# Separate DRAM table and index list for the upper-tile end rows

A Trainium2 kernel in raw Bass, reviewed for correctness before it was run.

## The reference

~~~python
import numpy as np
import jax
import jax.numpy as jnp
def _softmax(x, axis=-1):
    return jax.nn.softmax(x, axis=axis)
def _gelu(x):
    return jax.nn.gelu(x, approximate=True)
def _silu(x):
    return jax.nn.silu(x)
def _sigmoid(x):
    return jax.nn.sigmoid(x)
def _layernorm(x, axis=-1, eps=1e-05):
    m = jnp.mean(x, axis=axis, keepdims=True)
    v = jnp.var(x, axis=axis, keepdims=True)
    return (x - m) / jnp.sqrt(v + eps)
def _scatter_add(tgt, idx, src, axis=0):
    return tgt.at[idx].add(src)
def _segment_sum(src, seg, n):
    return jax.ops.segment_sum(src, seg, n)
kernel_name = 'mk_audio_tower_d1_tok_audfeat256_r4_4c1b69'
def setup_inputs(seed: int=0):
    np.random.seed(seed)
    _w = jnp.asarray
    def _rec_inputs():
        import jax
        import jax.numpy as jnp
        _rk = jax.random.key(seed)
        x = jax.random.uniform(jax.random.fold_in(_rk, 1), (8, 4, 375), jnp.float32, 0.0, 0.999986)
        return x
    x = _rec_inputs()
    def _L0_tok_setup():
        import jax, jax.numpy as jnp
        import numpy as np
        T = 8
        key = jax.random.key(seed)
        ks = jax.random.split(key, 9)
        bs, dims, L, d = (16, 4, 512, 64)
        x = jax.random.uniform(ks[0], (bs, dims, L), dtype=jnp.float32)
        s_in = 1.0 / np.sqrt(dims)
        s_d = 1.0 / np.sqrt(d)
        W1 = jax.random.uniform(ks[1], (d, dims), minval=-s_in, maxval=s_in, dtype=jnp.float32)
        b1 = jax.random.uniform(ks[2], (d,), minval=-s_in, maxval=s_in, dtype=jnp.float32)
        W2 = jax.random.uniform(ks[3], (d, d), minval=-s_d, maxval=s_d, dtype=jnp.float32)
        b2 = jax.random.uniform(ks[4], (d,), minval=-s_d, maxval=s_d, dtype=jnp.float32)
        W3 = jax.random.uniform(ks[5], (d, dims), minval=-s_in, maxval=s_in, dtype=jnp.float32)
        b3 = jax.random.uniform(ks[6], (d,), minval=-s_in, maxval=s_in, dtype=jnp.float32)
        W4 = jax.random.uniform(ks[7], (d, d), minval=-s_d, maxval=s_d, dtype=jnp.float32)
        b4 = jax.random.uniform(ks[8], (d,), minval=-s_d, maxval=s_d, dtype=jnp.float32)
        return dict(x=x, W1=W1, b1=b1, W2=W2, b2=b2, W3=W3, b3=b3, W4=W4, b4=b4)
    _L0_tok_all = _L0_tok_setup()
    _L0_tok_in = {k: v for k, v in _L0_tok_all.items() if k in ('W1', 'b1', 'W2', 'b2', 'W3', 'b3', 'W4', 'b4')}
    del _L0_tok_all
    def _L0_attn_setup():
        import jax, jax.numpy as jnp
        import numpy as np
        H = 8
        key = jax.random.key(seed)
        ks = jax.random.split(key, 10)
        B, N, D, E = (1, 1024, 64, 16384)
        s = 0.02
        return {'x': jax.random.normal(ks[0], (B, N, D), jnp.float32), 'edge_index': jax.random.randint(ks[1], (2, E), 0, N, jnp.int32), 'edge_attr': jax.random.normal(ks[2], (E, 3), jnp.float32), 'Wq': jax.random.normal(ks[3], (D, D), jnp.float32) * s, 'bq': jnp.zeros((D,), jnp.float32), 'Wk': jax.random.normal(ks[4], (D, D), jnp.float32) * s, 'bk': jnp.zeros((D,), jnp.float32), 'Wv': jax.random.normal(ks[5], (D, D), jnp.float32) * s, 'bv': jnp.zeros((D,), jnp.float32), 'Wo': jax.random.normal(ks[6], (D, D), jnp.float32) * s, 'bo': jnp.zeros((D,), jnp.float32), 'We': jax.random.normal(ks[7], (3, H), jnp.float32) * s, 'be': jnp.zeros((H,), jnp.float32)}
    _L0_attn_all = _L0_attn_setup()
    _L0_attn_in = {k: v for k, v in _L0_attn_all.items() if k in ('edge_index', 'edge_attr', 'Wq', 'bq', 'Wk', 'bk', 'Wv', 'bv', 'Wo', 'bo', 'We', 'be')}
    del _L0_attn_all
    def _L0_ffn_setup():
        import jax, jax.numpy as jnp
        import numpy as np
        B, N, D = (16, 1024, 64)
        NUM_EXPERTS, TOP_K, HEADS = (4, 2, 4)
        N_EDGES = 262144
        LN_EPS = 1e-05
        def _layernorm(x, g, b):
            mu = x.mean(-1, keepdims=True)
            var = ((x - mu) ** 2).mean(-1, keepdims=True)
            return (x - mu) * jax.lax.rsqrt(var + LN_EPS) * g + b
        def _forward(x, edge_index, W_gat, att_src, att_dst, b_gat, ln_gamma, ln_beta, W1, b1, W2, b2):
            Bc, Nc, Dc = x.shape
            M = Bc * Nc
            x_flat = x.reshape(M, Dc)
            h = (x_flat @ W_gat).reshape(M, HEADS, NUM_EXPERTS)
            loops = jnp.arange(M, dtype=edge_index.dtype)
            src = jnp.concatenate([edge_index[0], loops])
            dst = jnp.concatenate([edge_index[1], loops])
            a_src = (h * att_src).sum(-1)
            a_dst = (h * att_dst).sum(-1)
            e = jax.nn.leaky_relu(a_src[src] + a_dst[dst], negative_slope=0.2)
            e_max = jax.ops.segment_max(e, dst, num_segments=M)
            ee = jnp.exp(e - e_max[dst])
            denom = jax.ops.segment_sum(ee, dst, num_segments=M)
            alpha = ee / (denom[dst] + 1e-16)
            msg = h[src] * alpha[:, :, None]
            agg = jax.ops.segment_sum(msg, dst, num_segments=M).reshape(M, HEADS * NUM_EXPERTS) + b_gat
            scores = _layernorm(agg, ln_gamma, ln_beta).reshape(M, HEADS, NUM_EXPERTS).mean(1)
            scores = scores.reshape(Bc, Nc, NUM_EXPERTS)
            topk_s, topk_i = jax.lax.top_k(scores, TOP_K)
            w = jax.nn.softmax(topk_s, axis=-1)
            out = jnp.zeros_like(x)
            for ei in range(NUM_EXPERTS):
                g = jnp.where(topk_i == ei, w, 0.0).sum(-1)
                hh = jax.nn.gelu(x @ W1[ei] + b1[ei], approximate=False)
                out = out + g[..., None] * (hh @ W2[ei] + b2[ei])
            return out
        key = jax.random.key(seed)
        ks = jax.random.split(key, 8)
        s = 0.05
        return {'x': jax.random.normal(ks[0], (B, N, D), jnp.float32), 'W_gat': jax.random.normal(ks[1], (D, HEADS * NUM_EXPERTS), jnp.float32) * s, 'att_src': jax.random.normal(ks[2], (HEADS, NUM_EXPERTS), jnp.float32) * s, 'att_dst': jax.random.normal(ks[3], (HEADS, NUM_EXPERTS), jnp.float32) * s, 'b_gat': jnp.zeros((HEADS * NUM_EXPERTS,), jnp.float32), 'ln_gamma': jnp.ones((HEADS * NUM_EXPERTS,), jnp.float32), 'ln_beta': jnp.zeros((HEADS * NUM_EXPERTS,), jnp.float32), 'W1': jax.random.normal(ks[4], (NUM_EXPERTS, D, 2 * D), jnp.float32) * s, 'b1': jnp.zeros((NUM_EXPERTS, 2 * D), jnp.float32), 'W2': jax.random.normal(ks[5], (NUM_EXPERTS, 2 * D, D), jnp.float32) * s, 'b2': jnp.zeros((NUM_EXPERTS, D), jnp.float32), 'edge_index': jax.random.randint(ks[6], (2, N_EDGES), 0, B * N, jnp.int32)}
    _L0_ffn_all = _L0_ffn_setup()
    _L0_ffn_in = {k: v for k, v in _L0_ffn_all.items() if k in ('W_gat', 'att_src', 'att_dst', 'b_gat', 'ln_gamma', 'ln_beta', 'W1', 'b1', 'W2', 'b2', 'edge_index')}
    del _L0_ffn_all
    return {'x': x, 'L0_tok_W1': _L0_tok_in['W1'], 'L0_tok_b1': _L0_tok_in['b1'], 'L0_tok_W2': _L0_tok_in['W2'], 'L0_tok_b2': _L0_tok_in['b2'], 'L0_tok_W3': _L0_tok_in['W3'], 'L0_tok_b3': _L0_tok_in['b3'], 'L0_tok_W4': _L0_tok_in['W4'], 'L0_tok_b4': _L0_tok_in['b4'], 'L0_attn_edge_index': _L0_attn_in['edge_index'], 'L0_attn_edge_attr': _L0_attn_in['edge_attr'], 'L0_attn_Wq': _L0_attn_in['Wq'], 'L0_attn_bq': _L0_attn_in['bq'], 'L0_attn_Wk': _L0_attn_in['Wk'], 'L0_attn_bk': _L0_attn_in['bk'], 'L0_attn_Wv': _L0_attn_in['Wv'], 'L0_attn_bv': _L0_attn_in['bv'], 'L0_attn_Wo': _L0_attn_in['Wo'], 'L0_attn_bo': _L0_attn_in['bo'], 'L0_attn_We': _L0_attn_in['We'], 'L0_attn_be': _L0_attn_in['be'], 'L0_ffn_W_gat': _L0_ffn_in['W_gat'], 'L0_ffn_att_src': _L0_ffn_in['att_src'], 'L0_ffn_att_dst': _L0_ffn_in['att_dst'], 'L0_ffn_b_gat': _L0_ffn_in['b_gat'], 'L0_ffn_ln_gamma': _L0_ffn_in['ln_gamma'], 'L0_ffn_ln_beta': _L0_ffn_in['ln_beta'], 'L0_ffn_W1': _L0_ffn_in['W1'], 'L0_ffn_b1': _L0_ffn_in['b1'], 'L0_ffn_W2': _L0_ffn_in['W2'], 'L0_ffn_b2': _L0_ffn_in['b2'], 'L0_ffn_edge_index': _L0_ffn_in['edge_index']}
def reference(x, L0_tok_W1, L0_tok_b1, L0_tok_W2, L0_tok_b2, L0_tok_W3, L0_tok_b3, L0_tok_W4, L0_tok_b4, L0_attn_edge_index, L0_attn_edge_attr, L0_attn_Wq, L0_attn_bq, L0_attn_Wk, L0_attn_bk, L0_attn_Wv, L0_attn_bv, L0_attn_Wo, L0_attn_bo, L0_attn_We, L0_attn_be, L0_ffn_W_gat, L0_ffn_att_src, L0_ffn_att_dst, L0_ffn_b_gat, L0_ffn_ln_gamma, L0_ffn_ln_beta, L0_ffn_W1, L0_ffn_b1, L0_ffn_W2, L0_ffn_b2, L0_ffn_edge_index):
    import jax
    import jax.numpy as jnp
    def _L0_tok_ref(x, W1, b1, W2, b2, W3, b3, W4, b4):
        import jax, jax.numpy as jnp
        import numpy as np
        T = 8
        a = jnp.einsum('bdl,od->blo', x, W1) + b1
        bs, L, d = a.shape
        zcol = jnp.zeros((bs, 1, d), a.dtype)
        shift_r = lambda v: jnp.concatenate([zcol, v[:, :-1]], axis=1)
        shift_l = lambda v: jnp.concatenate([v[:, 1:], zcol], axis=1)
        up = jnp.zeros_like(a)
        down = jnp.zeros_like(a)
        for _ in range(T):
            up = jax.nn.relu(a + shift_r(up) @ W2.T + b2)
            down = jax.nn.relu(a + shift_l(down) @ W2.T + b2)
        c = jnp.einsum('bdl,od->blo', x, W3) + b3
        miu = jax.nn.relu(c + (shift_r(up) @ W4.T + b4) + (shift_l(down) @ W4.T + b4))
        return miu
    def _L0_attn_ref(x, edge_index, edge_attr, Wq, bq, Wk, bk, Wv, bv, Wo, bo, We, be):
        import jax, jax.numpy as jnp
        import numpy as np
        H = 8
        B, N, D = x.shape
        hd = D // H
        q = (x @ Wq + bq).reshape(B, N, H, hd)
        k = (x @ Wk + bk).reshape(B, N, H, hd)
        v = (x @ Wv + bv).reshape(B, N, H, hd)
        scores = jnp.einsum('bihd,bjhd->bhij', q, k) / jnp.sqrt(jnp.asarray(hd, x.dtype))
        eb = edge_attr @ We + be
        edge_tgt = edge_index[1]
        col_bias = jnp.zeros((H, N), x.dtype).at[:, edge_tgt].set(eb.T)
        scores = scores + col_bias[None, :, None, :]
        attn = jax.nn.softmax(scores, axis=-1)
        out = jnp.einsum('bhij,bjhd->bihd', attn, v).reshape(B, N, D)
        return out @ Wo + bo
    def _L0_ffn_ref(x, W_gat, att_src, att_dst, b_gat, ln_gamma, ln_beta, W1, b1, W2, b2, edge_index):
        import jax, jax.numpy as jnp
        import numpy as np
        B, N, D = (16, 1024, 64)
        NUM_EXPERTS, TOP_K, HEADS = (4, 2, 4)
        N_EDGES = 262144
        LN_EPS = 1e-05
        def _layernorm(x, g, b):
            mu = x.mean(-1, keepdims=True)
            var = ((x - mu) ** 2).mean(-1, keepdims=True)
            return (x - mu) * jax.lax.rsqrt(var + LN_EPS) * g + b
        def _forward(x, edge_index, W_gat, att_src, att_dst, b_gat, ln_gamma, ln_beta, W1, b1, W2, b2):
            Bc, Nc, Dc = x.shape
            M = Bc * Nc
            x_flat = x.reshape(M, Dc)
            h = (x_flat @ W_gat).reshape(M, HEADS, NUM_EXPERTS)
            loops = jnp.arange(M, dtype=edge_index.dtype)
            src = jnp.concatenate([edge_index[0], loops])
            dst = jnp.concatenate([edge_index[1], loops])
            a_src = (h * att_src).sum(-1)
            a_dst = (h * att_dst).sum(-1)
            e = jax.nn.leaky_relu(a_src[src] + a_dst[dst], negative_slope=0.2)
            e_max = jax.ops.segment_max(e, dst, num_segments=M)
            ee = jnp.exp(e - e_max[dst])
            denom = jax.ops.segment_sum(ee, dst, num_segments=M)
            alpha = ee / (denom[dst] + 1e-16)
            msg = h[src] * alpha[:, :, None]
            agg = jax.ops.segment_sum(msg, dst, num_segments=M).reshape(M, HEADS * NUM_EXPERTS) + b_gat
            scores = _layernorm(agg, ln_gamma, ln_beta).reshape(M, HEADS, NUM_EXPERTS).mean(1)
            scores = scores.reshape(Bc, Nc, NUM_EXPERTS)
            topk_s, topk_i = jax.lax.top_k(scores, TOP_K)
            w = jax.nn.softmax(topk_s, axis=-1)
            out = jnp.zeros_like(x)
            for ei in range(NUM_EXPERTS):
                g = jnp.where(topk_i == ei, w, 0.0).sum(-1)
                hh = jax.nn.gelu(x @ W1[ei] + b1[ei], approximate=False)
                out = out + g[..., None] * (hh @ W2[ei] + b2[ei])
            return out
        return _forward(x, edge_index, W_gat, att_src, att_dst, b_gat, ln_gamma, ln_beta, W1, b1, W2, b2)
    h = _L0_tok_ref(x, L0_tok_W1, L0_tok_b1, L0_tok_W2, L0_tok_b2, L0_tok_W3, L0_tok_b3, L0_tok_W4, L0_tok_b4)
    h = h + _L0_attn_ref(_layernorm(h, axis=-1), L0_attn_edge_index, L0_attn_edge_attr, L0_attn_Wq, L0_attn_bq, L0_attn_Wk, L0_attn_bk, L0_attn_Wv, L0_attn_bv, L0_attn_Wo, L0_attn_bo, L0_attn_We, L0_attn_be)
    h = h + _L0_ffn_ref(_layernorm(h, axis=-1), L0_ffn_W_gat, L0_ffn_att_src, L0_ffn_att_dst, L0_ffn_b_gat, L0_ffn_ln_gamma, L0_ffn_ln_beta, L0_ffn_W1, L0_ffn_b1, L0_ffn_W2, L0_ffn_b2, L0_ffn_edge_index)
    return h
_drawn_inputs = setup_inputs
def setup_inputs(seed=0):
    import zlib
    import numpy as np
    out = dict(_drawn_inputs(seed))
    spreads = {'L0_attn_bq': (0.0, 2.0),
     'L0_attn_bk': (0.0, 2.0),
     'L0_attn_bv': (0.0, 0.1),
     'L0_attn_bo': (0.0, 0.1),
     'L0_attn_be': (0.0, 2.0),
     'L0_ffn_b_gat': (0.0, 0.1),
     'L0_ffn_ln_gamma': (1.0, 0.2),
     'L0_ffn_ln_beta': (0.0, 0.1),
     'L0_ffn_b1': (0.0, 0.1),
     'L0_ffn_b2': (0.0, 0.1)}
    factors = {'L0_attn_edge_attr': 26.344,
     'L0_attn_Wq': 8.0,
     'L0_attn_Wk': 8.0,
     'L0_attn_We': 8.0,
     'L0_ffn_att_src': 4.272,
     'L0_ffn_att_dst': 16.429}
    for name, (base, spread) in spreads.items():
        noise = np.random.default_rng([zlib.crc32(name.encode()), seed]).standard_normal(out[name].shape)
        drawn = base * np.exp(spread * noise) if base else spread * noise
        out[name] = jnp.asarray(drawn.astype(out[name].dtype))
    for name, factor in factors.items():
        out[name] = (out[name] * factor).astype(out[name].dtype)
    return out
~~~

## The kernel before

This version passed the check below.

Parts that the change does not touch are left out, as marked.

~~~python
from contextlib import ExitStack
import numpy as np
import concourse.bass as bass
from concourse import mybir
F32 = mybir.dt.float32
F16 = mybir.dt.float16
BF16 = mybir.dt.bfloat16
I32 = mybir.dt.int32
ALU = mybir.AluOpType
ACT = mybir.ActivationFunctionType
AX = mybir.AxisListType.X
MAX_ALL = bass.bass_isa.ReduceOp.max
B, DIN, L, D = 8, 4, 375, 64
STEPS = 8
H, HD = 8, 8
M = B * L
P = 125
KT = L // P
NT = M // P
GH, EX = 4, 4
GF = GH * EX
HID = 2 * D
E_ATT = 16384
JA = E_ATT // 128
E_GAT = 262144
JG = E_GAT // 128
LAST = M - 1
EPS = 1e-5
NEG = -1e30
MAGIC = 12582912.0
CAP = 104
OWN_PARTS, OWN_KEEP = 4, 40
RANKS = 8
SLOTS = 128 * RANKS
SRC_BITS, TILE_BITS = 12, 5
SKIP = float(P * SLOTS + 72000)
SPLIT, LONG = 80, 96
UPPER = 12
GROUP = 64
PART, KEEP = 128, 48
NPART = JG // PART
KEPT = NPART * KEEP
HOTS = KEPT // 16
ATTR_AT = 8
FEW = 72
NO_SLOT = float(L * 128)
RES = 2 * GH + GF
Q_PART = (0, 0, 1, 0, 2, 1)
K_PART = (0, 1, 0, 2, 0, 1)
BIAS_ROW = 8 * len(Q_PART)
MAX_ROW = BIAS_ROW + 3
MAX_PARTS = 2
ONES_ROW = 3 * H
def constants():
# ... lines 55 to 58 left out
    for h in range(H):
        pair, base = h // 2, 64 * (h % 2)
        for c, (qp, kp) in enumerate(zip(Q_PART, K_PART)):
            for d in range(HD):
                sel[h * HD + d, 0, qp, pair, base + c * HD + d] = 1
                sel[64 + h * HD + d, 1, kp, pair, base + c * HD + d] = 1
        for part in range(3):
            q_ones[base + BIAS_ROW + part] = 1
            ext[h * 3 + part, pair, base + BIAS_ROW + part] = 1
            if part < MAX_PARTS:
                ext[ONES_ROW, pair, base + MAX_ROW + part] = 1
    eye = np.eye(128, dtype=np.float32)
    lane = np.broadcast_to(np.arange(128, dtype=np.float32), (128, 128))
    iota = np.broadcast_to(np.arange(512, dtype=np.float32), (128, 512))
    fold = np.ascontiguousarray(np.tile(np.eye(32, dtype=np.float32), (4, 1))[:, :NT])
    scale = np.ones((128, 1), np.float32)
    scale[:64] = HD ** -0.5
    hot = np.broadcast_to(np.arange(128, dtype=np.float32)[None, :, None], (128, 128, 16))
    hot = np.ascontiguousarray(hot).astype(bf)
    lower = np.tril(np.ones((EX, EX), np.float32), -1)
    return {
        "c_sel": sel.astype(bf), "c_ext": ext.astype(bf), "c_q_ones": q_ones, "c_fold": fold,
        "c_eye": eye, "c_eyeb": eye.astype(bf), "c_iota": np.ascontiguousarray(iota),
        "c_scale": scale, "c_hot": hot,
        "c_part": RANKS * np.arange(128, dtype=np.float32)[:, None],
        "c_lower": np.ascontiguousarray(np.broadcast_to(lower.reshape(1, -1), (128, EX * EX))),
    }
def graph_transformer_block(nc, x, w_step, w_in, w_mix, w_c,
                            att_tgt, att_attr, w_qk, w_v, w_o, w_e,
                            w_gat, att_vec, w1, b2, w2, gat_src, gat_dst,
                            c_sel, c_ext, c_q_ones, c_fold, c_eye, c_eyeb, c_iota, c_scale, c_hot, c_part, c_lower,
                            out):
    ctx = ExitStack()
    with ctx:
        def sb(name, shape, dt=F32):
            return ctx.enter_context(nc.sbuf_tensor(name, shape, dt))
        def sem(name):
            return ctx.enter_context(nc.semaphore(name))
        exchange = nc.dram_tensor("exchange", (P * SLOTS, 1), F32, kind="Internal").ap()
        node_rows = nc.dram_tensor("node_rows", (M, GF + GH), F32, kind="Internal").ap()
        beyond_few = nc.dram_tensor("beyond_few", (128, 1), F32, kind="Internal").ap()
        last_edges = nc.dram_tensor("last_edges", (L * 128, 1), F32, kind="Internal").ap()
        edge_rows = nc.dram_tensor("edge_rows", (P * CAP, RES), F32, kind="Internal").ap()
        ps = ctx.enter_context(nc.psum_tensor("ps", [128, 8, 512], F32))
        wstep = sb("wstep", [128, 128])
        win = sb("win", [6, 128])
        wmix = sb("wmix", [128, D])
        wc = sb("wc", [7, D])
        wqk = sb("wqk", [D + 1, 128])
        wv = sb("wv", [D + 1, (HD + 1) * H])
        wo = sb("wo", [D + 1, D])
        wgat = sb("wgat", [D, GF])
        we = sb("we", [128, 4, H])
        vecs = sb("vecs", [128, 5, GF])
        w1s = sb("w1s", [D + 1, EX, HID])
        w2s = sb("w2s", [HID, EX, D])
        b2s = sb("b2s", [128, EX, D])
        sel = sb("sel", [128, 2, 3, 4, 128], BF16)
        ext = sb("ext", [ONES_ROW + 1, 4, 128], BF16)
        q_ones = sb("q_ones", [128, 1])
        fold = sb("fold", [128, NT])
        kbias = sb("kbias", [128, 4, L], BF16)
        eye = sb("eye", [128, 128])
        eyeb = sb("eyeb", [128, 128], BF16)
        iota = sb("iota", [128, 512])
        qk_scale = sb("qk_scale", [128, 1])
        hot = sb("hot", [128, 128, 16], BF16)
        part = sb("part", [128, 1])
        lower = sb("lower", [128, EX * EX])
        tok_x = sb("tok_x", [128, B, L])
# ... lines 129 to 131 left out
        big = sb("big", [128, 8, JG])
        def view(first, at, shape, dt=F32):
            n = int(np.prod(shape))
            flat = big[:, first:8, :].rearrange("p a b -> p (a b)")
            flat = flat[:, at:at + n] if dt is F32 else flat[:, at:at + n // 2].bitcast(dt)
            names = "abcd"[:len(shape)]
# ... lines 138 to 161 left out
        tgt = sb("tgt", [128, JA])
        tgt_i = sb("tgt_i", [128, JA], I32)
        more_i = sb("more_i", [1, 1], I32)
        more_row = sb("more_row", [1, 128])
        more_top = sb("more_top", [1, 1])
        last = sb("last", [128, KT, 128])
        lastf = sb("lastf", [128, 2, KT])
        last_i = sb("last_i", [128, KT], I32)
        attr = sb("attr", [128, KT, 3])
        bias = sb("bias", [128, KT, H])
        bparts = sb("bparts", [128, KT, H, 3], BF16)
        biasT = sb("biasT", [ONES_ROW + 1, L], BF16)
        src_i = big[:, 0, :].bitcast(I32)
        dst_i = big[:, 1, :].bitcast(I32)
        f_tile, f_own, f_key, f_real, f_tmp = (big[:, k, :] for k in range(2, 7))
        kept = big[:, 7, 0:KEPT]
        kept_i, low_i, code_i = (big[:, k, 0:KEPT].bitcast(I32) for k in (0, 1, 2))
        no_count, kept_real = big[:, 3, 0:KEPT], big[:, 5, 0:KEPT]
        own_h = sb("own_h", [128, KEPT + 32], BF16)
        tile_h = sb("tile_h", [128, KEPT + 32], BF16)
        hot_own = sb("hot_own", [128, 2, 128, 16], BF16)
        hot_tile = sb("hot_tile", [128, 2, 32, 16], BF16)
        lane_list = sb("lane_list", [128, CAP])
        lane_int = sb("lane_int", [128, CAP], I32)
        lane_tmp = sb("lane_tmp", [128, 4, CAP])
        slot_i = sb("slot_i", [128, CAP], I32)
        own_tab = sb("own_tab", [128, SLOTS])
        own_list = sb("own_list", [128, CAP])
        own_int = sb("own_int", [128, CAP], I32)
        own_tmp_i = sb("own_tmp_i", [128, 2, CAP], I32)
        src_idx = sb("src_idx", [128, CAP], I32)
        seg = sb("seg", [128, CAP])
        keep = sb("keep", [128, CAP])
        member = sb("member", [128, CAP, NT])
        at_least = tok_x[:, :, :].rearrange("p a b -> p (a b)")[:, 0:NT * CAP].rearrange("p (t c) -> p t c", t=NT)
        spare = member[:, :, :].rearrange("p a b -> p (a b)")
        tgt_key, tgt_list, tgt_val, tgt_slot, tgt_new = (spare[:, k * JA:(k + 1) * JA] for k in range(5))
        tgt_no, tgt_j, tgt_slot_i = (spare[:, k * JA:(k + 1) * JA].bitcast(I32) for k in range(5, 8))
        endf = sb("endf", [128, 2, NT])
        end_idx = sb("end_idx", [128, NT], I32)
        has_real = sb("has_real", [128, NT])
        flags = sb("flags", [128, 5])
        clamped = sb("clamped", [128, NT])
        clampT = sb("clampT", [128, 128])
        got = state[:, :, :].rearrange("p a b -> p (a b)")[:, 0:CAP * (GF + GH)].rearrange(
            "p (c f) -> p c f", f=GF + GH)
        msg = view(7, 0, [CAP, GF])
        adst_e = sb("adst_e", [128, CAP, GH])
        score = sb("score", [128, CAP, GH])
        run_max = sb("run_max", [128, CAP, GH])
        expo = sb("expo", [128, 2, CAP, GH])
        tab = sb("tab", [128, NT, GF + GH])
        adst = sb("adst", [128, NT, GH])
        gprod = sb("gprod", [128, NT, GF])
        sums = sb("sums", [128, NT])
        lastrow = sb("lastrow", [128, GF + GH])
        ends = sb("ends", [128, NT, RES])
        st_max = sb("st_max", [128, NT, GH])
        st_den = sb("st_den", [128, NT, GH])
        st_num = sb("st_num", [128, NT, GF])
        s1, s2, s3, s4 = (sb(f"s{k}", [128, NT, GH]) for k in range(1, 5))
        acc = view(3, CAP * NT, [NT, RES])
        raw_i = sb("raw_i", [128, 2, GROUP], I32)
        over_i = sb("over_i", [1, 2], I32)
        flag_row = sb("flag_row", [1, 2])
        wts = sb("wts", [128, 3, NT, GH])
        gnum = sb("gnum", [128, NT, GF])
        gsq = sb("gsq", [128, NT, GF])
        own_row = sb("own_row", [128, 1])
        gate = sb("gate", [128, NT, EX])
        hid = tok_x[:, 0:EX, :]
        yexp = view(0, 0, [NT, EX, D])
        wide = view(3, 0, [CAP * NT])
        res = view(5, 0, [CAP, RES])
        tok_in = sem("tok_in")
        mix_in = sem("mix_in")
# ... lines 238 to 314 left out
        res_ready = sem("res_ready")
        res_out = sem("res_out")
        res_late_out = sem("res_late_out")
        ends_in = sem("ends_in")
        out_ready = sem("out_ready")
        out_done = sem("out_done")
        flags_ready = sem("flags_ready")
        flags_done = sem("flags_done")
        over_own = sem("over_own")
# ... lines 324 to 357 left out
        EARLY = 7
        N_CONSTS = 7
        N_WEIGHTS = 10
        HALF_U = ((0, 2), (64, 0))
        FIRST = [("qk", 0, 0), ("q0", 0, 0), ("k0", 0, 0), ("q1", 0, 0), ("k1", 0, 0), ("score", 0, 0), ("q2", 0, 0),
# ... lines 363 to 366 left out
        ASIDE = [[("qk", 2), ("max1", 0)], [("norm1", -1), ("q0", 2)], [("k0", 2), ("onT", -1)], [("q1", 2), ("v", 1)],
                 [("k1", 2), ("out", -1)], [("q2", 2), ("norm0", 0)], [("k2", 2), ("max0", 1)], [("q3", 2), ("k3", 2)]]
        NOT_SHARED = ("score", "exp", "pv", "hist", "owner6", "owner7")
# ... lines 370 to 392 left out
        N_FIRST, N_ZERO, N_TURN = shared(FIRST), shared(order(2, "hist", 0)), shared(order(2, "hist"))
        N_SIX = N_FIRST + N_ZERO + (B - 3) * N_TURN
        N_SEVEN = N_SIX + shared(order(1, "owner6"))
        N_SHARED = N_SEVEN + shared(order(0, "owner7"))
# ... lines 397 to 408 left out
        def _(sp):
            sp.dma_start(tgt_i[:, :], att_tgt).then_inc(tgt_in, 16)
            sp.dma_start(iota[:, :], c_iota).then_inc(tgt_in, 16)
            sp.dma_start(part[:, :], c_part).then_inc(tgt_in, 16)
            sp.dma_start(dst_i, gat_dst).then_inc(edges_in, 16)
            sp.dma_start(src_i, gat_src).then_inc(edges_in, 16)
# ... lines 415 to 424 left out
                          (lower[:, :], c_lower),
                          (we[:, :, :], w_e.rearrange("(o k) h -> o k h", o=1).to_broadcast([128, 4, H])),
                          (vecs[:, :, :], att_vec.rearrange("(o k) h -> o k h", o=1).to_broadcast([128, 5, GF]))):
                sp.dma_start(a, b_).then_inc(weights_in, 16)
            sp.wait_ge(tgt_listed, 1)
            sp.dma_start(beyond_few, tgt_list[:, FEW:FEW + 1]).then_inc(more_out, 16)
            sp.wait_ge(more_out, 16)
            sp.dma_start(more_row[0:1, :], beyond_few.rearrange("l a -> a l")).then_inc(more_in, 16)
            sp.wait_ge(last_written, 1)
            sp.dma_start(last[0:P, :, :], last_edges.rearrange("(k p l) a -> p k (l a)", k=KT, p=P)).then_inc(last_in, 16)
            with sp.Fori(0, B // 2) as i:
                for par in range(2):
                    for g, done in enumerate((max0_in, max1_in)):
                        sp.wait_ge(maxT_ready, 4 * i + 2 * par + g + 1)
                        for r in range(2):
                            for w in range(2):
                                to, at = 64 * w + MAX_ROW, (2 * w + r) * MAX_PARTS
                                sp.dma_start(qst[to:to + MAX_PARTS, par, 2 * g + r, :], maxT[at:at + MAX_PARTS, g, :]).then_inc(done, 16)
            sp.wait_ge(tab_ready, 1)
            sp.dma_start(node_rows.rearrange("(t p) f -> p t f", p=P), tab[0:P, :, :]).then_inc(tab_out, 16)
            sp.wait_ge(tab_out, 16)
            sp.dma_start(lastrow[:, :], node_rows[LAST:LAST + 1, :].to_broadcast([128, GF + GH])).then_inc(lastrow_in, 16)
            by_owner = edge_rows.rearrange("(p c) f -> p c f", p=P)
            sp.wait_ge(res_ready, 1)
            sp.dma_start(by_owner[:, 0:SPLIT, :], res[0:P, 0:SPLIT, :]).then_inc(res_out, 16)
            sp.wait_ge(res_ready, 2)
            sp.dma_start(by_owner[:, SPLIT:CAP, :], res[0:P, SPLIT:CAP, :]).then_inc(res_late_out, 16)
            def group_in(i):
                take(sp, g_next, 1)
                for k, a in enumerate((gat_src, gat_dst)):
                    flat = a.rearrange("(o p) j -> o (p j)", o=1)
                    sp.dma_start(raw_i[:, k, :], flat[:, bass.ds(i * GROUP, GROUP)].to_broadcast([128, GROUP])).then_inc(g_raw_in, 16)
                take(sp, g_res, 1)
                sp.dma_start(edge_rows.rearrange("(p c) f -> p c f", p=P), res[0:P, :, :]).then_inc(g_res_out, 16)
            if_lists_overflowed(sp, group_in)
            for half in range(2):
                t = slice(half * NT // 2, (half + 1) * NT // 2)
                sp.wait_ge(out_ready, half + 1)
                sp.dma_start(out.rearrange("b (k p) d -> p (b k) d", p=P)[:, t, :], h[0:P, t, :]).then_inc(out_done, 16)
            sp.wait_ge(out_done, 32)
        @block.gpsimd
        def _(pool):
            pool.memset(xaug[:, :, :], 1.0).then_inc(zeros_set, 1)
            pool.wait_ge(zeros_set, 1)
            pool.memset(own_tab[:, :], 0.0).then_inc(zeros_set, 1)
            def write_last(first, end, done):
                for c in range(first, end):
                    pool.indirect_dma_start(
                        out=last_edges, out_offset=bass.IndirectOffsetOnAxis(ap=tgt_slot_i[:, c:c + 1], axis=0),
                        in_=tgt_val[:, c:c + 1], in_offset=None,
                        bounds_check=L * 128 - 1, oob_is_err=False).then_inc(done, 16)
            pool.wait_ge(tgt_slots_ready, 1)
            pool.wait_ge(last_zeroed, 16)
# ... lines 478 to 483 left out
            pool.wait_ge(last_scattered, 16 * FEW)
            pool.sem_inc(last_written, 1)
            def gather_attributes():
                pool.wait_ge(last_ready, 1)
                for k in range(KT):
                    pool.indirect_dma_start(
                        out=attr[0:P, k, :], out_offset=None, in_=att_attr,
                        in_offset=bass.IndirectOffsetOnAxis(ap=last_i[0:P, k:k + 1], axis=0)).then_inc(attr_in, 16)
            pool.wait_ge(slots_ready, 1)
            pool.wait_ge(exchange_zeroed, 16)
            for c in range(CAP):
                if c == ATTR_AT:
                    gather_attributes()
                pool.indirect_dma_start(
                    out=exchange, out_offset=bass.IndirectOffsetOnAxis(ap=slot_i[:, c:c + 1], axis=0),
                    in_=lane_list[:, c:c + 1], in_offset=None,
                    bounds_check=P * SLOTS - 1, oob_is_err=False).then_inc(scattered, 16)
            pool.wait_ge(scattered, 16 * CAP)
            pool.dma_start(own_tab[0:P, :], exchange.rearrange("(p s) a -> p (s a)", p=P)).then_inc(table_in, 16)
            def gather_rows(first, end, done):
                for c in range(first, end):
                    pool.indirect_dma_start(
                        out=got[0:P, c, :], out_offset=None, in_=node_rows,
                        in_offset=bass.IndirectOffsetOnAxis(ap=src_idx[0:P, c:c + 1], axis=0)).then_inc(done, 16)
            def gather_ends(first, end, done):
                for t in range(first, end):
                    pool.indirect_dma_start(
                        out=ends[0:P, t, :], out_offset=None, in_=edge_rows,
                        in_offset=bass.IndirectOffsetOnAxis(ap=end_idx[0:P, t:t + 1], axis=0)).then_inc(done, 16)
            pool.wait_ge(lists_ready, 1)
            pool.wait_ge(tab_out, 16)
            gather_rows(0, SPLIT, gathered)
            gather_rows(SPLIT, LONG, gathered_late)
            pool.wait_ge(over_ready, 1)
            long_ = pool.value_load(over_i[0:1, 1:2], min_val=0, max_val=1)
            with pool.If(long_ > 0):
                gather_rows(LONG, CAP, long_in)
                pool.wait_ge(long_in, 16 * (CAP - LONG))
            pool.sem_inc(long_gathered, 1)
            pool.wait_ge(res_out, 16)
            gather_ends(UPPER, NT, ends_in)
            pool.wait_ge(res_late_out, 16)
            gather_ends(0, UPPER, ends_in)
            def landed(done, n, tell):
                pool.wait_ge(done, 16 * n)
                pool.dma_reset(range(done.num, done.num + 1))
                pool.sem_clear(done)
                pool.sem_inc(tell, 1)
            def group_rows(i):
                take(pool, g_lists, 1)
                gather_rows(0, GROUP, g_gathered)
                landed(g_gathered, GROUP, g_rows_in)
                take(pool, g_res_out, 16)
                gather_ends(0, NT, g_ends_gathered)
                landed(g_ends_gathered, NT, g_ends_in)
            if_lists_overflowed(pool, group_rows)
        @block.tensor
        def _(pe):
            pe.wait_ge(tok_in, 64)
            for b in range(B):
                pe.matmul(ps[:, b, 0:L], win[0:6, :], xaug[0:6, b, :], start=True, stop=True).then_inc(tok_sum, 1)
            pe.wait_ge(state_zeroed, 1)
            with pe.Fori(1, STEPS) as r:
                for b in range(B):
                    pe.wait_ge(tok_state, (r - 1) * (2 * B) + 2 * (b + 1))
                    pe.matmul(ps[:, b, 0:L], eye[:, :], add_in[:, b, :], start=True, stop=False)
# ... lines 550 to 642 left out
            for m in (N_FIRST - 2, N_FIRST - 1):
                pe.wait_ge(*first_free_of(m))
            pe.sem_inc(misc_free, (N_FIRST + 1) // 2)
            def turn(b, par, n, ahead, extra, behind=1):
                for kind, k, off in order(ahead, extra, behind):
# ... lines 648 to 697 left out
            gat(B - 1)
            pe.wait_ge(flags_ready, 1)
            pe.matmul(ps[0:1, 6, 0:128], flags[:, 3:4], eye[:, :], start=True, stop=True)
            pe.matmul(ps[0:1, 6, 128:256], own_list[0:P, LONG:LONG + 1], eye[0:P, :], start=True,
                      stop=True).then_inc(flags_done, 1)
            pe.sem_inc(y_full, EX)
            def hidden(b, e):
                pe.matmul(ps[:, e, 0:L], w1s[:, e, :], xT[:, bass.ds(b * L, L)], start=True, stop=True).then_inc(hid_full, 1)
            def outputs(b, e):
                pe.wait_ge(y_copied, b * EX + e + 1)
# ... lines 708 to 724 left out
        def _(act):
# ... lines 726 to 756 left out
            def batch_in(b, par):
                act.activation(xb[0:D, par, :], xT[0:D, bass.ds(b * L, L)], ACT.Copy).then_inc(xb_ready, 1)
            def passed(kind, par, n, b, first=False, bank=7, free=misc_free):
                if kind == "qk":
                    act.wait_ge(misc_full, n + 1)
# ... lines 762 to 850 left out
        def _(v):
            own = Own(v, vec)
            did, settle = own.did, own.settle
            def bc(ap, axis, shape):
                return ap.unsqueeze(axis).to_broadcast(shape)
            v.memset(state[:, :, :], 0.0).then_inc(state_zeroed, 1)
# ... lines 857 to 893 left out
            def edge_keys(src, dst, key, own_tile, tile, source, tmp):
# ... lines 895 to 903 left out
                settle()
                did(v.scalar_tensor_tensor(out=key, in0=own_tile, scalar=float(2 ** SRC_BITS), in1=source,
                                           op0=ALU.mult, op1=ALU.add))
                settle()
                did(v.scalar_tensor_tensor(out=key, in0=dst, scalar=float(M), in1=key, op0=ALU.is_lt, op1=ALU.mult))
            edge_keys(src_i, dst_i, f_key, f_own, f_tile, f_real, f_tmp)
            v.wait_ge(more_in, 16)
# ... lines 911 to 914 left out
            for r in range(KEEP // 8):
# ... lines 916 to 922 left out
                settle()
            did(v.tensor_reduce(flags[:, 4:5], f_key, AX, ALU.max))
            did(v.tensor_scalar(kept_i, kept, 0.0, None, ALU.max))
            settle()
            did(v.tensor_scalar(low_i, kept_i, 2 ** SRC_BITS - 1, None, ALU.bitwise_and))
            settle()
            did(v.scalar_tensor_tensor(out=kept_real, in0=low_i, scalar=float(LAST + 1), in1=kept,
                                       op0=ALU.is_lt, op1=ALU.mult))
            did(v.tensor_scalar(no_count, low_i, float(LAST + 1), 200.0, ALU.is_lt, ALU.mult))
            settle()
            for c in range(0, CAP, 8):
# ... lines 934 to 936 left out
                settle()
            did(v.tensor_reduce(flags[:, 0:1], kept_real, AX, ALU.max))
            did(v.tensor_scalar(lane_list[:, :], lane_list[:, :], 0.0, None, ALU.max))
            settle()
# ... lines 941 to 951 left out
            settle()
            did(v.scalar_tensor_tensor(out=slot, in0=lane_own, scalar=float(SLOTS), in1=rank, op0=ALU.mult, op1=ALU.add))
            did(v.tensor_scalar(same, rank, float(RANKS), None, ALU.is_lt))
            settle()
            v.wait_ge(consts_in, 16 * N_CONSTS)
            did(v.tensor_scalar(slot, slot, part[:, 0:1], -SKIP, ALU.add, ALU.add))
            did(v.scalar_tensor_tensor(out=same, in0=lane_list[:, :], scalar=0.0, in1=same, op0=ALU.is_gt, op1=ALU.mult))
            did(v.tensor_scalar(lane_own, rank, float(RANKS), None, ALU.is_ge))
            settle()
            did(v.tensor_tensor(slot, slot, same, ALU.mult))
            did(v.scalar_tensor_tensor(out=lane_own, in0=lane_list[:, :], scalar=0.0, in1=lane_own, op0=ALU.is_gt, op1=ALU.mult))
            settle()
            did(v.tensor_reduce(flags[:, 1:2], lane_own, AX, ALU.max))
            settle()
            did(v.tensor_tensor(flags[:, 4:5], flags[:, 4:5], flags[:, 1:2], ALU.max))
            v.tensor_scalar(slot_i[:, :], slot, SKIP, None, ALU.add).then_inc(slots_ready, 1)
            did(v.tensor_scalar(code_i, kept_i, SRC_BITS, 2 ** TILE_BITS - 1, ALU.logical_shift_right, ALU.bitwise_and))
# ... lines 969 to 975 left out
            def hot_block(i, par):
                v.tensor_tensor(hot_own[:, par, 0:P, :], bc(own_h[:, bass.ds(i * 16, 16)], 1, [128, P, 16]),
                                hot[:, 0:P, :], ALU.is_equal)
                v.tensor_tensor(hot_tile[:, par, :, :], bc(tile_h[:, bass.ds(i * 16, 16)], 1, [128, 32, 16]),
                                hot[:, 0:32, :], ALU.is_equal).then_inc(hot_ready, 1)
            hot_block(0, 0)
# ... lines 982 to 1054 left out
            def decode(ready):
# ... lines 1056 to 1078 left out
                did(v.tensor_scalar(keep[0:P, :], keep[0:P, :], -1.0, -NEG, ALU.add, ALU.mult))
                did(v.tensor_reduce(endf[0:P, 0, :], at_least[0:P, :, :], AX, ALU.add))
                did(v.tensor_scalar(own_row[0:P, :], part[0:P, :], float(CAP) / RANKS, None, ALU.mult))
                settle()
                did(v.tensor_tensor(has_real[0:P, 0:NT - 1], endf[0:P, 0, 0:NT - 1], endf[0:P, 0, 1:NT], ALU.is_gt))
                did(v.tensor_scalar(has_real[0:P, NT - 1:NT], endf[0:P, 0, NT - 1:NT], 0.0, None, ALU.is_gt))
                did(v.tensor_scalar(endf[0:P, 1, :], endf[0:P, 0, :], -1.0, 0.0, ALU.add, ALU.max))
                settle()
                yield
                v.tensor_scalar(end_idx[0:P, :], endf[0:P, 1, :], own_row[0:P, 0:1], None, ALU.add).then_inc(ready, 1)
            def owner_steps():
                v.wait_ge(table_in, 16)
                for r in range(OWN_KEEP // 8):
                    quarter_round(r)
                    yield
                did(v.tensor_reduce(flags[0:P, 1:2], own_tab[0:P, :], AX, ALU.max))
                for c in range(0, CAP, 8):
                    owner_round(c)
                    if c % 40 == 32:
                        yield
                did(v.tensor_reduce(flags[0:P, 2:3], own_some, AX, ALU.max))
                settle()
                did(v.tensor_reduce(flags[:, 3:4], flags[:, 0:3], AX, ALU.max))
                settle()
                did(v.tensor_tensor(flags[:, 3:4], flags[:, 3:4], flags[:, 4:5], ALU.max))
                settle()
                yield
                yield from decode(lists_ready)
                did(v.tensor_scalar(flags[0:P, 1:2], endf[0:P, 0, UPPER:UPPER + 1], float(SPLIT), None, ALU.is_gt))
                settle()
                v.tensor_tensor(flags[0:P, 3:4], flags[0:P, 3:4], flags[0:P, 1:2], ALU.max).then_inc(flags_ready, 1)
            owner_work = owner_steps()
            def make_parts(b, written):
                v.wait_ge(*written)
                v.tensor_tensor(rest[:, :], qk32[:, :], parts[:, 0, :], ALU.subtract).then_inc(cut, 1)
                v.wait_ge(cut, 2 * b + 1)
                v.tensor_copy(parts[:, 1, :], rest[:, :]).then_inc(cut, 1)
                v.wait_ge(cut, 2 * b + 2)
                v.tensor_tensor(parts[:, 2, :], rest[:, :], parts[:, 1, :], ALU.subtract).then_inc(parts_ready, 1)
            def passed(kind, par, n, b, bank=7, free=misc_free):
                if kind == "qk":
                    make_parts(b, first_free_of(n) if isinstance(n, int) and n < N_FIRST else (misc_free, n + 1))
                elif kind in ("k0", "k1", "k2", "k3"):
                    v.wait_ge(misc_full, n + 1)
                    v.tensor_tensor(kst[:, par, int(kind[1]), :], ps[:, bank, 0:L], kbias[:, int(kind[1]), :],
                                    ALU.add).then_inc(free, 1)
                elif kind in ("max0", "max1"):
                    g = int(kind[3])
                    v.wait_ge(max_done, b * H + 4 * g + 4)
                    high, low = (nparts[0:P, g, :, :, :, c] for c in range(MAX_PARTS))
                    top = negmax[0:P, :, 4 * g:4 * g + 4].rearrange("p k (r w) -> p k w r", w=2)
                    v.tensor_copy(high, top).then_inc(ncut, 1)
                    v.wait_ge(ncut, 2 * b + g + 1)
                    v.tensor_tensor(low, top, high, ALU.subtract).then_inc(negmax_ready, 1)
                    v.wait_ge(misc_full, n + 1)
                    v.tensor_copy(maxT[:, g, :], ps[0:MAX_PARTS * H // 2, bank, 0:L]).then_inc(maxT_ready, 1)
                    v.wait_ge(maxT_ready, 2 * b + g + 1)
                    v.sem_inc(free, 1)
                elif kind in ("norm0", "norm1"):
                    g = int(kind[4])
# ... lines 1139 to 1145 left out
                elif kind == "out":
                    v.wait_ge(misc_full, n + 1)
                    rows = h[0:P, bass.ds(b * KT, KT), :]
                    v.tensor_tensor(rows, ps[0:P, bank, 0:KT * D].rearrange("p (k d) -> p k d", k=KT), rows,
                                    ALU.add).then_inc(rows_added, 1)
                    v.wait_ge(rows_added, b + 1)
                    v.sem_inc(free, 1)
            def maxima(c, k):
                v.wait_ge(score_full, c * H + k + 1)
# ... lines 1155 to 1196 left out
            r16 = [P, NT, GF]
            def by_head(ap):
                return ap.rearrange("p t (h e) -> p t h e", h=GH)
            did(v.tensor_tensor(gprod[0:P, :, :], hg, bc(vecs[0:P, 0, :], 1, r16), ALU.mult))
            did(v.tensor_copy(tab[0:P, :, 0:GF], hg))
            settle()
            did(v.tensor_reduce(tab[0:P, :, GF:GF + GH], by_head(gprod[0:P, :, :]), AX, ALU.add))
            settle()
            v.sem_inc(tab_ready, 1)
            v.tensor_tensor(gprod[0:P, :, :], hg, bc(vecs[0:P, 1, :], 1, r16), ALU.mult).then_inc(gat_read, 1)
            v.wait_ge(flags_done, 1)
# ... lines 1208 to 1221 left out
            def expert_outputs(b):
                for e in range(EX):
                    v.wait_ge(y_full, b * EX + e + EX + 1)
                    v.tensor_tensor(yexp[0:P, bass.ds(b * KT, KT), e, :],
                                    ps[0:P, 4 + e, 0:KT * D].rearrange("p (k d) -> p k d", k=KT),
                                    bc(b2s[0:P, e, :], 1, [P, KT, D]), ALU.add).then_inc(y_copied, 1)
            v.sem_inc(y_copied, EX)
            with v.Fori(0, EARLY) as b:
                expert_outputs(b)
# ... lines 1231 to 1236 left out
            def clamped_scores():
                did(v.tensor_tensor(e_clamp, adst[0:P, :, :], bc(lastrow[0:P, GF:GF + GH], 1, r4), ALU.add))
                did(v.tensor_scalar(endf[0:P, 0, :], clamped[0:P, :], 0.0, None, ALU.is_gt))
                settle()
                did(v.scalar_tensor_tensor(out=e_clamp, in0=e_clamp, scalar=0.2, in1=e_clamp, op0=ALU.mult, op1=ALU.max))
                did(v.tensor_scalar(endf[0:P, 0, :], endf[0:P, 0, :], -1.0, -NEG, ALU.add, ALU.mult))
                settle()
                did(v.tensor_tensor(e_clamp, e_clamp, bc(endf[0:P, 0, :], 2, r4), ALU.add))
                settle()
                did(v.tensor_tensor(mask, e_self, e_clamp, ALU.max))
            clamped_scores()
            def edge_sums(c0, c1, ask_exp):
                n, c = c1 - c0, slice(c0, c1)
                d0 = max(c0, 1)
                d, before = slice(d0, c1), slice(d0 - 1, c1 - 1)
                def so_far(ap, start):
                    return ap[:, c0 - 1:c0] if c0 else start
                did(v.tensor_tensor(score[0:P, c, :], got[0:P, c, GF:GF + GH], adst_e[0:P, c, :], ALU.add))
                if c0 == 0:
# ... lines 1256 to 1265 left out
                did(v.tensor_tensor(expo[0:P, 1, c, :], score[0:P, c, :], run_max[0:P, c, :], ALU.subtract))
                did(v.tensor_copy(res[0:P, c, 0:GH], run_max[0:P, c, :]))
                settle()
                did(v.tensor_tensor(expo[0:P, 0, d, :], expo[0:P, 0, d, :], bc(keep[0:P, d], 2, [P, c1 - d0, GH]),
# ... lines 1270 to 1274 left out
                for g in range(GH):
                    did(v.tensor_tensor_scan(res[0:P, c, GH + g], decay[:, :, g], weight[:, :, g],
                                             so_far(res[0:P, :, GH + g], 0.0), ALU.mult, ALU.add))
                settle()
                for f in range(GF):
                    did(v.tensor_tensor_scan(res[0:P, c, 2 * GH + f], decay[:, :, f // EX], msg[0:P, c, f],
                                             so_far(res[0:P, :, 2 * GH + f], 0.0), ALU.mult, ALU.add))
                settle()
            def ask_exp(n):
                v.sem_inc(exp_in, 1)
                v.wait_ge(exp_out, n)
            v.wait_ge(gathered, 16 * SPLIT)
            edge_sums(0, SPLIT, lambda: ask_exp(1))
            v.sem_inc(res_ready, 1)
            v.wait_ge(gathered_late, 16 * (LONG - SPLIT))
            v.wait_ge(long_gathered, 1)
            edge_sums(SPLIT, CAP, lambda: ask_exp(2))
            v.sem_inc(res_ready, 1)
            with v.Fori(EARLY, B) as b:
                expert_outputs(b)
# ... lines 1295 to 1297 left out
            did(v.tensor_tensor(h[0:P, :, :], h[0:P, :, :], yexp[0:P, :, 0, :], ALU.add))
            v.wait_ge(ends_in, 16 * NT)
            settle()
            def ask_group_exp():
                settle()
                v.sem_inc(g_exp_in, 1)
                take(v, g_exp_out, 1)
            r4 = [P, NT, GH]
            def group_sums(i):
                v.sem_clear(vec)
                own.n = 0
                v.sem_inc(g_next, 1)
                take(v, g_raw_in, 32)
                raw = [lane_tmp[0:P, k, 0:GROUP] for k in range(4)]
# ... lines 1312 to 1478 left out
_ARGS = ("x", "w_step", "w_in", "w_mix", "w_c", "att_tgt", "att_attr", "w_qk", "w_v", "w_o", "w_e",
# ... lines 1480 to 1515 left out
def kernel(**inputs):
# ... lines 1517 to 1522 left out
    for name, a in laid.items():
        a = np.ascontiguousarray(a)
        arrays[f"in_{name}"] = a
        args[name] = nc.dram_tensor(f"in_{name}", a.shape, mybir.dt.from_np(a.dtype), kind="ExternalInput").ap()
    out = nc.dram_tensor("out_dram", (B, L, D), F32, kind="ExternalOutput").ap()
# ... lines 1528 to 1531 left out
~~~

## The change

The per-owner running sums for the first SPLIT list positions are written to a DRAM table of their own, `upper_rows`, as well as to `edge_rows`. The end rows of tiles UPPER and above are then gathered from a table that the later write of positions SPLIT to CAP never touches. A second index list, `upper_idx`, is clamped to SPLIT-1 and uses a row pitch of SPLIT, so every index stays inside the new table. The copy into `edge_rows` moves to `res_late_out`, and the lower-tile gathers wait for both of its halves.

~~~diff
--- before.py
+++ after.py
@@ -96,8 +96,9 @@
             return ctx.enter_context(nc.semaphore(name))
         exchange = nc.dram_tensor("exchange", (P * SLOTS, 1), F32, kind="Internal").ap()
         node_rows = nc.dram_tensor("node_rows", (M, GF + GH), F32, kind="Internal").ap()
         beyond_few = nc.dram_tensor("beyond_few", (128, 1), F32, kind="Internal").ap()
+        upper_rows = nc.dram_tensor("upper_rows", (P * SPLIT, RES), F32, kind="Internal").ap()
         last_edges = nc.dram_tensor("last_edges", (L * 128, 1), F32, kind="Internal").ap()
         edge_rows = nc.dram_tensor("edge_rows", (P * CAP, RES), F32, kind="Internal").ap()
         ps = ctx.enter_context(nc.psum_tensor("ps", [128, 8, 512], F32))
         wstep = sb("wstep", [128, 128])
@@ -197,8 +198,9 @@
         spare = member[:, :, :].rearrange("p a b -> p (a b)")
         tgt_key, tgt_list, tgt_val, tgt_slot, tgt_new = (spare[:, k * JA:(k + 1) * JA] for k in range(5))
         tgt_no, tgt_j, tgt_slot_i = (spare[:, k * JA:(k + 1) * JA].bitcast(I32) for k in range(5, 8))
         endf = sb("endf", [128, 2, NT])
+        upper_idx = sb("upper_idx", [128, NT], I32)
         end_idx = sb("end_idx", [128, NT], I32)
         has_real = sb("has_real", [128, NT])
         flags = sb("flags", [128, 5])
         clamped = sb("clamped", [128, NT])
@@ -445,9 +447,10 @@
             sp.wait_ge(tab_out, 16)
             sp.dma_start(lastrow[:, :], node_rows[LAST:LAST + 1, :].to_broadcast([128, GF + GH])).then_inc(lastrow_in, 16)
             by_owner = edge_rows.rearrange("(p c) f -> p c f", p=P)
             sp.wait_ge(res_ready, 1)
-            sp.dma_start(by_owner[:, 0:SPLIT, :], res[0:P, 0:SPLIT, :]).then_inc(res_out, 16)
+            sp.dma_start(upper_rows.rearrange("(p c) f -> p c f", p=P), res[0:P, 0:SPLIT, :]).then_inc(res_out, 16)
+            sp.dma_start(by_owner[:, 0:SPLIT, :], res[0:P, 0:SPLIT, :]).then_inc(res_late_out, 16)
             sp.wait_ge(res_ready, 2)
             sp.dma_start(by_owner[:, SPLIT:CAP, :], res[0:P, SPLIT:CAP, :]).then_inc(res_late_out, 16)
             def group_in(i):
                 take(sp, g_next, 1)
@@ -504,13 +507,13 @@
                 for c in range(first, end):
                     pool.indirect_dma_start(
                         out=got[0:P, c, :], out_offset=None, in_=node_rows,
                         in_offset=bass.IndirectOffsetOnAxis(ap=src_idx[0:P, c:c + 1], axis=0)).then_inc(done, 16)
-            def gather_ends(first, end, done):
+            def gather_ends(first, end, done, table=edge_rows, idx=end_idx):
                 for t in range(first, end):
                     pool.indirect_dma_start(
-                        out=ends[0:P, t, :], out_offset=None, in_=edge_rows,
-                        in_offset=bass.IndirectOffsetOnAxis(ap=end_idx[0:P, t:t + 1], axis=0)).then_inc(done, 16)
+                        out=ends[0:P, t, :], out_offset=None, in_=table,
+                        in_offset=bass.IndirectOffsetOnAxis(ap=idx[0:P, t:t + 1], axis=0)).then_inc(done, 16)
             pool.wait_ge(lists_ready, 1)
             pool.wait_ge(tab_out, 16)
             gather_rows(0, SPLIT, gathered)
             gather_rows(SPLIT, LONG, gathered_late)
@@ -520,10 +523,10 @@
                 gather_rows(LONG, CAP, long_in)
                 pool.wait_ge(long_in, 16 * (CAP - LONG))
             pool.sem_inc(long_gathered, 1)
             pool.wait_ge(res_out, 16)
-            gather_ends(UPPER, NT, ends_in)
-            pool.wait_ge(res_late_out, 16)
+            gather_ends(UPPER, NT, ends_in, upper_rows, upper_idx)
+            pool.wait_ge(res_late_out, 32)
             gather_ends(0, UPPER, ends_in)
             def landed(done, n, tell):
                 pool.wait_ge(done, 16 * n)
                 pool.dma_reset(range(done.num, done.num + 1))
@@ -1104,10 +1107,14 @@
                 settle()
                 yield
                 yield from decode(lists_ready)
                 did(v.tensor_scalar(flags[0:P, 1:2], endf[0:P, 0, UPPER:UPPER + 1], float(SPLIT), None, ALU.is_gt))
-                settle()
-                v.tensor_tensor(flags[0:P, 3:4], flags[0:P, 3:4], flags[0:P, 1:2], ALU.max).then_inc(flags_ready, 1)
+                did(v.tensor_scalar(own_row[0:P, :], part[0:P, :], float(SPLIT) / RANKS, None, ALU.mult))
+                settle()
+                did(v.tensor_tensor(flags[0:P, 3:4], flags[0:P, 3:4], flags[0:P, 1:2], ALU.max))
+                did(v.tensor_scalar(upper_idx[0:P, :], endf[0:P, 1, :], float(SPLIT - 1), own_row[0:P, 0:1], ALU.min, ALU.add))
+                settle()
+                v.sem_inc(flags_ready, 1)
             owner_work = owner_steps()
             def make_parts(b, written):
                 v.wait_ge(*written)
                 v.tensor_tensor(rest[:, :], qk32[:, :], parts[:, 0, :], ALU.subtract).then_inc(cut, 1)
~~~

## The check

The check is the build for the chip, then a run in the instruction-level simulator with its race detector on. The run must end, and the outputs must be finite and agree with the reference within bounds. The ways it can end:

A. it passes
B. a data race: two accesses to the same memory (SBUF, PSUM or DRAM) that nothing orders, a PSUM bank conflict among them
C. a semaphore race: a wait that different increments can meet, or an increment or clear that is not ordered with a wait and can change what the wait sees
D. deadlock or hang: instructions wait on each other for ever, whether the build finds the cycle, the simulator stops, or the run times out
E. NaN or inf turns up in an output or on the way
F. wrong values: finite, but they differ from the reference by more than the check allows
G. a read of memory that was never written or still holds another tile's data, or an access out of bounds
H. the build refuses the kernel: no space, an operand or instruction that the hardware rules do not allow, or a check of the builder such as low-precision accumulation
I. the chip stops the program with an error

## The review, before the run

**`own_row` reuse (least trusted place).** `decode` ends with `v.tensor_scalar(end_idx[0:P, :], endf[0:P, 1, :], own_row[0:P, 0:1], ...).then_inc(ready, 1)`. That instruction counts on `lists_ready`, not on `vec`. One instruction later, `did(v.tensor_scalar(own_row[0:P, :], part[0:P, :], float(SPLIT) / RANKS, ...))` overwrites `own_row`, with no wait between.

This is a write after a read on one engine. VectorE is a strict FIFO, and the reader takes its pointer scalar before a later instruction can write it. The same-engine hazard the Trainium skill's VectorE page documents is read after write. `hot_block` already relies on in-order VectorE completion, since only its second instruction increments `hot_ready`. A checker that demanded a completed semaphore for this order too would report a race here. No visible line of the passing version shows an unsettled case of the same kind, so this stays the main risk.

**New read-after-write pairs.** The new `own_row` and `flags[0:P, 1:2]` are both `did`, then `settle()`, then read. `upper_idx` and `flags[0:P, 3:4]` are both `did` and settled before `v.sem_inc(flags_ready, 1)`. PE therefore still reads a finished `flags` column, and the semaphore still gets one increment. No yield was added to the generator.

**`upper_idx` to GpSimd.** `lists_ready` fires before `upper_idx` exists, so it does not order the two. The gather also sits behind `pool.wait_ge(res_out, 16)`. That needs the SP DMA, which needs `res_ready` 1, which VectorE raises after this settle. The order holds.

**Index values.** `part` is 8p, so 8p · 80/8 = 80p. The index is min(end, 79) + 80p, at most 124·80 + 79 = 9999. The table has 125·80 = 10000 rows. All values are exact in fp32, and there are no negatives because `endf[.., 1, :]` is clamped at 0.

**Clamp.** `endf[0]` counts entries at or above a tile, so it does not increase with t. If `endf[0][UPPER]` is at most 80, every upper tile's end is at most 79 and the clamp changes nothing. Otherwise the existing flag sends the kernel to the group path.

**Group path.** It calls `gather_ends(0, NT, g_ends_gathered)` with the defaults `edge_rows` and `end_idx`. `decode` rewrites `own_row` with the CAP pitch before each use of it for `end_idx`, and the main-path `upper_idx` read is already settled by then.

**`upper_rows`.** One DMA from `res[0:P, 0:SPLIT, :]` writes every row and all 24 columns. The only reader waits for the full `res_out` count of 16. Nothing writes the table again.

**`edge_rows`.** Two DMAs write disjoint rows, 0 to 79 and 80 to 103, each adding 16 to `res_late_out`. The reader waits for 32, the whole sum, so no partial mix can satisfy it. Per the Trainium skill's DMA page, a full count means the data has landed.

**`res` in flight.** Both early DMAs only read `res[.., 0:SPLIT]`. `edge_sums(SPLIT, CAP, ...)` writes positions 80 and up, and reads 79 only as a scan seed. By the visible offsets, `res` (from plane 5) is disjoint from `yexp` (planes 0–2), `acc` (within planes 3–4) and `msg` (plane 7). The later rewrite of `res` comes after `ends_in`, which is downstream of both waits.

**Counts.** The gathers are still 12 + 12 = 24, so `v.wait_ge(ends_in, 16 * NT)` is met. SP's new DMA adds no wait, so no new cycle appears.

**Build.** `upper_idx` costs 96 bytes per partition. The kernel aliases buffers heavily and parts of the allocation are not shown, so a small space risk remains. A `tensor_scalar` mixing a pointer scalar and an immediate is already used for `slot`. Here the order is reversed, with the immediate first.

**Numerics.** The same rows reach `ends`, so outputs should be unchanged.

Chances: A 70%, B 18%, C 2%, D 1%, E 1%, F 3%, G 1%, H 3%, I 1%.

Forecast: A.

## The result

The version failed with a data race.

~~~text
RaceCondition: Single-core race (core 0)
WRITE(own_row) without proper synchronization with prior op READ(own_row) which is DVE instruction #777, but this WRITE is only synchronized with DVE instructions through #776.
Prior Instruction I-5787 : DVE TensorScalarPtr out=[dt.int32@end_idx_set:[[24, 125], [1, 24]]] in=[dt.float32@endf_set+24:[[48, 125], [1, 24]], dt.float32@own_row_set:[[1, 125], [1, 1]]] op0=AluOpType.add reverse0=False op1=AluOpType.bypass reverse1=False apply_transpose=False is_tensor_scalar_addr=False is_scalar_tensor_tensor=False is_tensor_tensor_scan=False negate_second_output=False  update:S[lists_ready]++1
Current Instruction I-5789 : DVE TensorScalarPtr out=[dt.float32@own_row_set:[[1, 125], [1, 1]]] in=[dt.float32@part_set:[[1, 125], [1, 1]], 10] op0=AluOpType.mult reverse0=False op1=AluOpType.bypass reverse1=False apply_transpose=False is_tensor_scalar_addr=False is_scalar_tensor_tensor=False is_tensor_tensor_scan=False negate_second_output=False  update:S[vec]++1
~~~

## The repair

A later version passed the same check. Against the failing version:

~~~diff
--- before.py
+++ after.py
@@ -1101,18 +1101,19 @@
                         yield
                 did(v.tensor_reduce(flags[0:P, 2:3], own_some, AX, ALU.max))
                 settle()
                 did(v.tensor_reduce(flags[:, 3:4], flags[:, 0:3], AX, ALU.max))
                 settle()
                 did(v.tensor_tensor(flags[:, 3:4], flags[:, 3:4], flags[:, 4:5], ALU.max))
                 settle()
                 yield
                 yield from decode(lists_ready)
+                v.wait_ge(lists_ready, 1)
                 did(v.tensor_scalar(flags[0:P, 1:2], endf[0:P, 0, UPPER:UPPER + 1], float(SPLIT), None, ALU.is_gt))
                 did(v.tensor_scalar(own_row[0:P, :], part[0:P, :], float(SPLIT) / RANKS, None, ALU.mult))
                 settle()
                 did(v.tensor_tensor(flags[0:P, 3:4], flags[0:P, 3:4], flags[0:P, 1:2], ALU.max))
                 did(v.tensor_scalar(upper_idx[0:P, :], endf[0:P, 1, :], float(SPLIT - 1), own_row[0:P, 0:1], ALU.min, ALU.add))
                 settle()
                 v.sem_inc(flags_ready, 1)
             owner_work = owner_steps()
             def make_parts(b, written):
~~~

## Why

The fault lies in the second use of `own_row`. `decode` ends with

`v.tensor_scalar(end_idx[0:P, :], endf[0:P, 1, :], own_row[0:P, 0:1], None, ALU.add).then_inc(ready, 1)`

where `ready` is `lists_ready` on this path. This instruction reads `own_row` as a per-partition scalar. Its own increment goes to `lists_ready`, and it is not wrapped in `did`.

Control then returns to `owner_steps` with no yield after that instruction. The change adds there

`did(v.tensor_scalar(own_row[0:P, :], part[0:P, :], float(SPLIT) / RANKS, None, ALU.mult))`

which overwrites the same `own_row`. Only the `flags[0:P, 1:2]` comparison stands between the two, and no wait does.

The last `settle()` in front of the read is the one before `yield` in `decode`, so it cannot cover the read. The `settle()` after the write comes too late. `did` and `settle` track `vec`, and the read does not increment `vec`, so a settle placed straight after the read would not wait for it either.

The message agrees line by line. The prior instruction I-5787 has `end_idx_set` as output, `own_row_set` as an input, and `update:S[lists_ready]++1`. The current instruction I-5789 writes `own_row_set` from `part_set` with the constant 10, which is `float(SPLIT) / RANKS` = 80/8, and carries `update:S[vec]++1`. The read is DVE instruction #777. The write is synchronized only through #776, so the Vector queue had never waited for the read to complete.

The version before passed because `owner_steps` wrote `own_row` only once, inside `decode`, ahead of the read. Nothing after `decode` in that generator touched it. The change gave the scratch column a second value with a row pitch of SPLIT instead of CAP.

The repair adds one line, `v.wait_ge(lists_ready, 1)`, directly after `yield from decode(lists_ready)`. The increment it waits for is attached to the reading instruction, so the later write can start only once the read has completed.

That is a real order and not a silencing of the check. It cannot hang the queue, since the increment comes from an earlier instruction of the same queue. The line sits above the `flags` comparison too, but only the `own_row` write needs it.

That one line is the whole difference between the failing and the passing version. The new table `upper_rows`, the clamped `upper_idx`, the extra DMA into `upper_rows` and the wait of 32 on `res_late_out` are unchanged in the version that passed. They have nothing to do with the failure.

A separate scratch column for the SPLIT pitch would also remove the shared bytes (not run). The failing run stops at the race, so it does not show whether its values would have been right.

## On a chip

The evidence does not settle whether a chip would go wrong: the Trainium skill's VectorE page measures stale data for a same-engine read after write with no semaphore, says one intervening Vector op removes it, and gives no measurement for a write after a read. Here the two instructions share an in-order queue with one other Vector op between them, so harm looks unlikely. If the write did overtake the read, `end_idx` would be built from 80p instead of 104p and wrong rows would be gathered.

## The review in hindsight

The review found the exact pair of instructions, called it the least trusted place, and still forecast A with 18% on B. The step that went wrong is resting the forecast on "VectorE is a strict FIFO, and the reader takes its pointer scalar before a later instruction can write it." Issue order was taken as enough for the race detector, which wants an observed completion.

The support offered, `hot_block`, is a different pattern. There the second instruction increments `hot_ready`, so a later completion is there to be waited for. Nothing waits between the two uses of `own_row`.

The visible code leaned the other way, though its settles also serve reads of newly written values. `slot` is computed from `lane_own`, and a `settle()` stands before `lane_own` is written again. In the passing `owner_steps`, `flags[:, 0:3]` is read and settled before `flags[0:P, 1:2]` is rewritten. The review itself noted that "No visible line of the passing version shows an unsettled case of the same kind." That observation, together with a reader that increments `lists_ready` and not `vec`, called for more weight on B.

The remaining checks, on index ranges, the count of 32 and the clamp, are consistent with the repair, which left all of those lines unchanged.

## What to carry to other kernels

When a change gives a scratch buffer a second value, find the last reader of the first value and the semaphore that reader increments. If that reader signals another semaphore than the one the local settle waits for, check which completion is really waited for before the write: a settle whose last counted instruction comes before the reader does not cover it, even when both instructions are on the same engine. A wait on the reader's own semaphore is one repair. In this run the race detector did not take same-engine program order as order for a write after a read.
